# A change to a kernel

A Trainium2 kernel in Tile. Each change is traced through the code before it is run; then its result is given, and at the end why.

## The reference

~~~python
import numpy as np
import jax
import jax.numpy as jnp
def _softmax(x, axis=-1):
    return jax.nn.softmax(x, axis=axis)
def _gelu(x):
    return jax.nn.gelu(x, approximate=True)
def _silu(x):
    return jax.nn.silu(x)
def _sigmoid(x):
    return jax.nn.sigmoid(x)
def _layernorm(x, axis=-1, eps=1e-05):
    m = jnp.mean(x, axis=axis, keepdims=True)
    v = jnp.var(x, axis=axis, keepdims=True)
    return (x - m) / jnp.sqrt(v + eps)
def _scatter_add(tgt, idx, src, axis=0):
    return tgt.at[idx].add(src)
def _segment_sum(src, seg, n):
    return jax.ops.segment_sum(src, seg, n)
kernel_name = 'mk_gnn_preln_d2_gnn_r8_844b83'
def setup_inputs(seed: int=0):
    np.random.seed(seed)
    _w = jnp.asarray
    def _rec_inputs():
        import jax
        import jax.numpy as jnp
        _gk = jax.random.key(seed)
        x = -0.0002117 + 1 * jax.random.normal(jax.random.fold_in(_gk, 1), (6250, 512), jnp.float32)
        src = jax.random.randint(jax.random.fold_in(_gk, 2), (100000,), 0, 6250, jnp.int32)
        dst = jnp.minimum((6250 * jax.random.uniform(jax.random.fold_in(_gk, 3), (100000,)) ** 2.0).astype(jnp.int32), 49999)
        _o = jnp.argsort(dst, stable=True)
        src = src[_o]
        dst = dst[_o]
        edge_attr_8 = jax.random.uniform(jax.random.fold_in(_gk, 13), (100000, 8), jnp.float32, 0.0, 1)
        return (x, src, dst, edge_attr_8)
    x, src, dst, edge_attr_8 = _rec_inputs()
    def _L0_gnn_setup():
        import jax, jax.numpy as jnp
        import numpy as np
        N = 6250
        E = 100000
        IN_DIM = 512
        OUT_DIM = 64
        NUM_HEADS = 8
        NEG_SLOPE = 0.2
        key = jax.random.key(seed)
        ks = jax.random.split(key, 8)
        feat = jax.random.normal(ks[0], (N, IN_DIM), dtype=jnp.float32)
        dist = jax.random.uniform(ks[1], (E, NUM_HEADS), dtype=jnp.float32)
        src = jax.random.randint(ks[2], (E,), 0, N, dtype=jnp.int32)
        dst = jax.random.randint(ks[3], (E,), 0, N, dtype=jnp.int32)
        W = jax.random.normal(ks[4], (NUM_HEADS * OUT_DIM, IN_DIM), dtype=jnp.float32) / np.sqrt(IN_DIM)
        b = jax.random.normal(ks[5], (NUM_HEADS * OUT_DIM,), dtype=jnp.float32) * 0.01
        w_att_src = jax.random.normal(ks[6], (NUM_HEADS, OUT_DIM), dtype=jnp.float32)
        w_att_dst = jax.random.normal(ks[7], (NUM_HEADS, OUT_DIM), dtype=jnp.float32)
        return {'feat': feat, 'dist': dist, 'src': src, 'dst': dst, 'W': W, 'b': b, 'w_att_src': w_att_src, 'w_att_dst': w_att_dst}
    _L0_gnn_all = _L0_gnn_setup()
    _L0_gnn_in = {k: v for k, v in _L0_gnn_all.items() if k in ('W', 'b', 'w_att_src', 'w_att_dst')}
    del _L0_gnn_all
    def _L1_gnn_setup():
        import jax, jax.numpy as jnp
        import numpy as np
        N_NODES = 1250
        N_EDGES = 20000
        IN_DIM = 512
        OUT_DIM = 512
        LN_EPS = 1e-05
        key = jax.random.key(seed)
        k_x, k_src, k_ws, k_wn = jax.random.split(key, 4)
        x = jax.random.normal(k_x, (N_NODES, IN_DIM), dtype=jnp.float32)
        edge_src = jax.random.randint(k_src, (N_EDGES,), 0, N_NODES, dtype=jnp.int32)
        edge_dst = jnp.repeat(jnp.arange(N_NODES, dtype=jnp.int32), N_EDGES // N_NODES)
        deg = jnp.full((N_NODES,), float(N_EDGES // N_NODES), dtype=jnp.float32)
        scale = 1.0 / np.sqrt(IN_DIM)
        W_self = jax.random.normal(k_ws, (OUT_DIM, IN_DIM), dtype=jnp.float32) * scale
        W_neigh = jax.random.normal(k_wn, (OUT_DIM, IN_DIM), dtype=jnp.float32) * scale
        bias = jnp.zeros((OUT_DIM,), dtype=jnp.float32)
        gamma = jnp.ones((OUT_DIM,), dtype=jnp.float32)
        beta = jnp.zeros((OUT_DIM,), dtype=jnp.float32)
        return {'x': x, 'edge_src': edge_src, 'edge_dst': edge_dst, 'deg': deg, 'W_self': W_self, 'W_neigh': W_neigh, 'bias': bias, 'gamma': gamma, 'beta': beta}
    _L1_gnn_all = _L1_gnn_setup()
    _L1_gnn_in = {k: v for k, v in _L1_gnn_all.items() if k in ('W_self', 'W_neigh', 'bias', 'gamma', 'beta')}
    del _L1_gnn_all
    return {'x': x, 'src': src, 'dst': dst, 'edge_attr_8': edge_attr_8, 'L0_gnn_W': _L0_gnn_in['W'], 'L0_gnn_b': _L0_gnn_in['b'], 'L0_gnn_w_att_src': _L0_gnn_in['w_att_src'], 'L0_gnn_w_att_dst': _L0_gnn_in['w_att_dst'], 'L1_gnn_W_self': _L1_gnn_in['W_self'], 'L1_gnn_W_neigh': _L1_gnn_in['W_neigh'], 'L1_gnn_bias': _L1_gnn_in['bias'], 'L1_gnn_gamma': _L1_gnn_in['gamma'], 'L1_gnn_beta': _L1_gnn_in['beta']}
def reference(x, src, dst, edge_attr_8, L0_gnn_W, L0_gnn_b, L0_gnn_w_att_src, L0_gnn_w_att_dst, L1_gnn_W_self, L1_gnn_W_neigh, L1_gnn_bias, L1_gnn_gamma, L1_gnn_beta):
    import jax
    import jax.numpy as jnp
    def _L0_gnn_ref(feat, dist, src, dst, W, b, w_att_src, w_att_dst):
        import jax, jax.numpy as jnp
        import numpy as np
        N = 6250
        E = 100000
        IN_DIM = 512
        OUT_DIM = 64
        NUM_HEADS = 8
        NEG_SLOPE = 0.2
        h = jax.nn.leaky_relu(feat @ W.T + b, negative_slope=NEG_SLOPE)
        h = h.reshape(N, NUM_HEADS, OUT_DIM)
        e_src = jnp.sum(h * w_att_src, axis=-1)
        e_dst = jnp.sum(h * w_att_dst, axis=-1)
        e = jax.nn.leaky_relu(e_src[src] + e_dst[dst], negative_slope=NEG_SLOPE)
        m = jax.ops.segment_max(e, dst, num_segments=N)
        ex = jnp.exp(e - m[dst])
        s = jax.ops.segment_sum(ex, dst, num_segments=N)
        a = ex / s[dst] * dist
        msg = h[src] * a[:, :, None]
        out = jax.ops.segment_sum(msg, dst, num_segments=N)
        return out.reshape(N, NUM_HEADS * OUT_DIM)
    def _L1_gnn_ref(x, edge_src, edge_dst, deg, W_self, W_neigh, bias, gamma, beta):
        import jax, jax.numpy as jnp
        import numpy as np
        N_NODES = 1250
        N_EDGES = 20000
        IN_DIM = 512
        OUT_DIM = 512
        LN_EPS = 1e-05
        n = x.shape[0]
        h_self = jnp.einsum('nd,od->no', x, W_self)
        neigh_sum = jax.ops.segment_sum(x[edge_src], edge_dst, num_segments=n)
        neigh_mean = neigh_sum / jnp.maximum(deg, 1.0)[:, None]
        h_neigh = jnp.einsum('nd,od->no', neigh_mean, W_neigh)
        h = h_self + h_neigh + bias
        mu = jnp.mean(h, axis=-1, keepdims=True)
        var = jnp.mean(jnp.square(h - mu), axis=-1, keepdims=True)
        h = (h - mu) * jax.lax.rsqrt(var + LN_EPS)
        return h * gamma + beta
    deg = jnp.maximum(jax.ops.segment_sum(jnp.ones(dst.shape, jnp.float32), dst, num_segments=6250), 1.0)
    h = jnp.maximum(_layernorm(x, axis=-1), 0.0)
    x = x + _L0_gnn_ref(h, edge_attr_8, src, dst, L0_gnn_W, L0_gnn_b, L0_gnn_w_att_src, L0_gnn_w_att_dst)
    h = jnp.maximum(_layernorm(x, axis=-1), 0.0)
    x = x + _L1_gnn_ref(h, src, dst, deg, L1_gnn_W_self, L1_gnn_W_neigh, L1_gnn_bias, L1_gnn_gamma, L1_gnn_beta)
    return x
_drawn_inputs = setup_inputs
def setup_inputs(seed=0):
    import zlib
    import numpy as np
    out = dict(_drawn_inputs(seed))
    spreads = {'L1_gnn_bias': (0.0, 0.1), 'L1_gnn_gamma': (1.0, 0.2), 'L1_gnn_beta': (0.0, 0.1)}
    factors = {'L0_gnn_b': 8.0}
    for name, (base, spread) in spreads.items():
        noise = np.random.default_rng([zlib.crc32(name.encode()), seed]).standard_normal(out[name].shape)
        drawn = base * np.exp(spread * noise) if base else spread * noise
        out[name] = jnp.asarray(drawn.astype(out[name].dtype))
    for name, factor in factors.items():
        out[name] = (out[name] * factor).astype(out[name].dtype)
    return out
~~~

## The kernel

This version passes the check below. Parts that the changes do not touch are left out, as marked.

~~~python
from contextlib import ExitStack
import concourse.bass as bass
import concourse.tile as tile
from concourse import mybir
from concourse.bass import ds
from concourse._compat import with_exitstack
FT = mybir.dt.float32
FR = mybir.dt.float32r
I32 = mybir.dt.int32
AF = mybir.ActivationFunctionType
OP = mybir.AluOpType
AX = mybir.AxisListType
N, D, E, H = 6250, 512, 100000, 8
NT = 49
NP = 57 * 128
SPARE = 49
NQ = 4
NL = 196
ES = NL * 128
T = 3
NW = 66
M = 64
LA = 2
NB = 4
KR = 9
PADE = E + 25440
PADROW = NP - 1
S0, SA_, SB = 9, 6, 7
SLOT = {S0 + SB * a + b: a * SA_ + b for a in range(10) for b in range(SA_) if S0 + SB * a + b < NW}
TS = 6
# ... lines 31 to 36 stand in the diff
BIG = 1.0e38
EPS = 1e-5
@with_exitstack
def gnn_kernel(ctx, tc, x, srcp, dstp, attrp, wt0, b0, wsrc, wdst, wts, wtn, bias1, gamma1, beta1, out):
    nc = tc.nc
    V, A, G, S, P = nc.vector, nc.scalar, nc.gpsimd, nc.sync, nc.tensor
    order = ExitStack()
# ... lines 44 to 50 stand in the diff
    acc1_d = dram("acc1_d", [NP, D])
    h1_d = dram("h1_d", [NP, D])
    con = ctx.enter_context(tc.tile_pool(name="con", bufs=1))
    m_ = [0]
    ps = ctx.enter_context(tc.tile_pool(name="ps", bufs=1, space=bass.MemoryType.PSUM))
    def bank(tag, bufs=1):
        if tag == "m":
            m_[0] ^= 1
            tag, bufs = ("b", "f")[m_[0]], 1
        return ps.tile([128, 512], FT, name="ps_" + tag, tag=tag, bufs=bufs)
    w_ = [0]
    def bank_w():
        w_[0] = (w_[0] + 1) % 3
        return bank("c") if w_[0] == 2 else bank("w", 2)
    def step(gen):
        return next(gen, None)
    pro = ExitStack()
    wp = pro.enter_context(tc.tile_pool(name="wp", bufs=1))
    A.preload_act_table_set("natural_log_exp_and_others")
    jp = wp.tile([128, 128], I32, name="jp")
    G.iota(jp, pattern=[[1, 128]], base=0, channel_multiplier=-1)
    ident = con.tile([128, 128], FT, name="ident")
    V.tensor_scalar(ident, jp, 0.0, None, op0=OP.is_equal)
    iota = con.tile([128, 256], FT, name="iota")
    G.iota(iota, pattern=[[1, 256]], base=0, channel_multiplier=0, allow_small_or_imprecise_dtypes=True)
    kj = con.tile([128, 128], FT, name="kj")
    V.tensor_scalar(kj, jp, -1.0, None, op0=OP.mult)
    V.memset(kj[0:64, 64:128], 999.0)
    V.memset(kj[64:128, 0:64], 999.0)
    ones = wp.tile([128, 128], FT, name="ones")
    V.memset(ones, 1.0)
    diag = con.tile([128, H + 1], FT, name="diag")
    V.tensor_reduce(diag[:, 0:H], ident[:, 0:NQ * H].rearrange("p (q c) -> p c q", q=NQ), axis=AX.X, op=OP.add)
    V.tensor_copy(diag[:, H:H + 1], diag[:, 0:1])
    qm = con.tile([128, NQ], FT, name="qm")
    V.tensor_reduce(qm, ident[:, 0:NQ * H].rearrange("p (q c) -> p q c", q=NQ), axis=AX.X, op=OP.add)
    rhsf = []
    for i in range(2):
        t_ = con.tile([128, H + 1], FT, name=f"rhsf{i}")
        V.tensor_copy(t_, diag)
        rhsf.append(t_)
    exs = []
    for i in range(2):
        t_ = con.tile([128, T, NQ, H + 1], FT, name=f"ex{i}")
        V.memset(t_, 1.0)
        exs.append(t_)
    edb = []
    for i in range(6):
        t_ = con.tile([128, NQ * H], FT, name=f"edb{i}")
        G.memset(t_, 0.0)
        edb.append(t_)
    slc = con.tile([128, NS + 1, 12], FT, name="slc")
    pcol = con.tile([128, 1], FT, name="pcol")
    V.tensor_scalar(pcol, jp[:, 0:1], -1.0, None, op0=OP.mult)
    def pad_rows():
        zrow = wp.tile([128, D + 16], FT, name="zrow")
        G.memset(zrow, 0.0)
        a, n = divmod(NP - N, 128)
        for acc, w in ((acc0_d, AW), (acc1_d, D)):
            for i in range(a):
                S.dma_start(acc[N + i * 128:N + i * 128 + 128, :], zrow[:, 0:w])
                yield
            S.dma_start(acc[N + a * 128:NP, :], zrow[:n, 0:w])
        S.dma_start(pen_d[:, ES:ES + 128], zrow[0:NQ * H, 0:128])
    ones2 = con.tile([2, 128], FR, name="ones2")
    V.tensor_copy(ones2, ones[0:2, :])
    def load_rows(tmp, src, eng=A):
        b2 = tmp.tile([128, D], FT, name="tmp_b")[0:2]
        eng.dma_start(b2, bass.AP(tensor=src.tensor, offset=src.offset, ap=[[0, 2], [1, D]]))
        return b2
    def split_rows(keep, tmp, b2, name, eng=V):
        hi = tmp.tile([128, D], FR, name="tmp_hi")[0:2]
        eng.tensor_copy(hi, b2)
        lo = tmp.tile([128, D], FT, name="tmp_lo")[0:2]
        eng.tensor_tensor(out=lo, in0=b2, in1=hi.bitcast(FT), op=OP.subtract)
        eng.tensor_scalar(b2, hi.bitcast(FT), ident[0:2, 0:1], None, op0=OP.mult)
        rows = keep.tile([2, D], FR, name=name + "_rows")
        eng.tensor_scalar(lo, lo, ident[0:2, 1:2], None, op0=OP.mult)
        eng.tensor_tensor(out=rows, in0=lo, in1=b2, op=OP.add)
        return rows
# ... lines 131 to 172 left out
    dpool = pro.enter_context(tc.tile_pool(name="dpool", bufs=2))
# ... lines 174 to 194 left out
    S.dma_start(bqi, bass.AP(tensor=dstp.tensor, offset=dstp.offset + 1 + E // 4, ap=[[0, 128], [E // 4, 3]]),
                allow_slow_non_contiguous=True)
# ... lines 197 to 275 left out
    def i_pen():
        pen = ip.tile([98, NQ, 2, 128], FT, name="pen_n")
        G.tensor_tensor(out=pen, in0=dnnf, in1=dppf, op=OP.subtract)
        yield
        yield
        G.tensor_scalar(pen, pen, 0.0, -BIG, op0=OP.is_gt, op1=OP.mult)
# ... lines 282 to 313 left out
    def i_rel():
        w = NW - 1
        for q in range(NQ):
            p_, q2 = divmod(q, 2)
            G.tensor_tensor(out=dsr[:, 0:w, p_, :, q2], in0=dstt[:, q, 0:w * T].rearrange("p (w j) -> p w j", j=T),
                            in1=bbs[:, q, 0:w].unsqueeze(2).to_broadcast([128, w, T]), op=OP.subtract)
            G.tensor_tensor(out=dsr[:, w, p_, 0:1, q2], in0=dstt[:, q, w * T:w * T + 1], in1=bbs[:, q, w:w + 1],
# ... lines 321 to 342 left out
    def i_slot1():
        G.iota(sl_at, pattern=[[SB, 10], [1, SA_]], base=S0, channel_multiplier=0, allow_small_or_imprecise_dtypes=True)
        G.iota(spare, pattern=[[0, 16], [1, 8]], base=SPARE, channel_multiplier=0, allow_small_or_imprecise_dtypes=True)
# ... lines 346 to 373 left out
        V.tensor_scalar(late, pcol[0:R], float(NT), 1000.0, op0=OP.is_ge, op1=OP.mult)
# ... lines 375 to 426 left out
    def i_flag():
# ... lines 428 to 452 left out
        V.tensor_scalar(f[:, 4:5], sl["tm"][0:1, NT - 1:NT], float(NS), None, op0=OP.is_ge)
# ... lines 454 to 459 left out
        V.tensor_reduce(f[:, 6:7], f[:, 0:6], axis=AX.X, op=OP.max)
        V.tensor_copy(flag, f[:, 6:7])
        yield
    spare = ip.tile([128, 128], FT, name="spare")
    oh2 = ip.tile([R, 128], FT, name="oh2")
    sl_at = ip.tile([128, 10 * SA_], FT, name="sl_at")
    def tables():
        for f in (i_convert, i_count, i_starts, i_load, i_float):
            yield from f()
        for f in range(2):
            yield from i_turn(dnnf, dstt, f)
        for f in (i_base, i_spread):
            yield from f()
        for f in range(2):
            yield from i_turn(snf, idx, f)
        for f in (i_pen, i_attr, i_rel, i_shift, i_slot1, i_slot2, i_slot3, i_flag):
            yield from f()
    def by_act(t):
        return sizes[where[t][0]] == 5 and where[t][1] >= SPLIT
    def stats(t):
        g, i = where[t]
        n = sizes[g]
        if i == 0:
            mvg[g] = [dpool.tile([128, 5, 2], FT, name=n_) for n_ in ("mv", "av")[0:1 + (n == 5)]]
        mv, av = mvg[g][0], mvg[g][-1]
        if by_act(t):
            junk = dpool.tile([128, D], FT, name="junk_a", bufs=1)
            A.activation(junk, xg[g][:, i], AF.Copy, scale=-1.0 / D, accum_out=av[:, i, 0:1])
            A.activation(junk, xg[g][:, i], AF.Square, bias=av[:, i, 0:1], accum_out=av[:, i, 1:2])
        else:
            s6 = dpool.tile([128, 6], FT, name="s6")
            V.bn_stats(s6, xg[g][:, i])
            V.bn_aggr(mv[:, i], s6)
        if i == n - 1:
            work.append(scales(g))
    def scales(g):
        mv, av, n = mvg[g][0], mvg.pop(g)[-1], sizes[g]
        if by_act(first[g] + n - 1):
            for c, f in ((0, -1.0), (1, 1.0 / D)):
                V.tensor_scalar(mv[:, SPLIT:n, c], av[:, SPLIT:n, c], f, None, op0=OP.mult)
                yield
        rsg[g] = yield from rstd_of(dpool, mv[:, 0:n, 1], 5, "pr", n=n)
        nbg[g] = dpool.tile([128, 5], FT, name="nbg")
        V.scalar_tensor_tensor(nbg[g][:, 0:n], mv[:, 0:n, 0], -1.0, rsg[g][:, 0:n], op0=OP.mult, op1=OP.mult)
    def product(pt, hi, lo, whi_, wlo_, last, stop=False):
        for k in range(4):
            for a_, w_ in ((hi, whi_), (hi, wlo_), (lo, whi_)):
                P.matmul(pt, a_[:, k], w_[:, k], start=not last[0], stop=stop and k == 3 and w_ is whi_ and a_ is lo)
                last[0] = True
    def norm(t):
        g, i = where[t]
        st["hn", t] = hn = dpool.tile([128, D], FT, name="hn")
        A.activation(hn, xg[g][:, i], AF.Identity, scale=rsg[g][:, i:i + 1], bias=nbg[g][:, i:i + 1])
    def turn(t):
        hn = st.pop(("hn", t))
        pt = bank("tb"[t % 2])
        for k in range(4):
            P.transpose(pt[:, k * 128:k * 128 + 128], hn[:, k * 128:k * 128 + 128], ident)
        hi = dpool.tile([128, 4, 128], FR, name="hi", bufs=4)
        A.activation(hi.rearrange("p k n -> p (k n)"), pt, AF.Relu)
        lo = dpool.tile([128, 4, 128], FR, name="lo", bufs=4)
        V.scalar_tensor_tensor(lo.rearrange("p k n -> p (k n)"), pt, 0.0, hi.rearrange("p k n -> p (k n)").bitcast(FT),
                               op0=OP.max, op1=OP.subtract)
        st["hl", t] = (hi, lo)
    def multiply(t):
        hi, lo = st.pop(("hl", t))
        pm = bank_w()
        last = [False]
        product(pm, hi, lo, whi, wlo, last)
        P.matmul(pm, ones2, brow0, start=False, stop=True)
        st["pm", t] = pm
    def mult(t):
        pm = st.pop(("pm", t))
        raw = dpool.tile([128, D], FT, name="raw")
        A.activation(raw, pm, AF.Copy)
        hr = dpool.tile([128, RW + H], FT, name="hr", bufs=5)
        V.scalar_tensor_tensor(hr[:, 0:D], raw, 0.2, raw, op0=OP.mult, op1=OP.max)
        pr = dpool.tile([128, 2, D], FT, name="pr", bufs=3)
        (G if t < NT - 2 else V).tensor_tensor(out=pr, in0=hr[:, None, 0:D].to_broadcast([128, 2, D]), in1=watt, op=OP.mult)
        st["pr", t] = (pr, hr)
# ... lines 540 to 546 stand in the diff
            pass
    work = []
    tb, pads = tables(), pad_rows()
    def fill(n):
        while work and n:
            try:
                next(work[0])
                n -= 1
            except StopIteration:
                work.pop(0)
    brow0 = split_rows(wp, tmp, b0_2, "b0", G)
    stats(0)
    fill(99)
    norm(0)
    for t in range(1, 4):
        stats(t)
    whi, wlo = split_weight(wp, raw0, "w0")
    turn(0)
    fill(99)
    norm(1)
    multiply(0)
    for t in range(4, 7):
        stats(t)
    turn(1)
    load_x(4)
    norm(2)
    fill(99)
    mult(0)
    LEAD = 10
    seen = 7
    for t in range(NT):
        if t + 3 < NT:
            norm(t + 3)
            g, i = where[t + 3]
            if i == sizes[g] - 1 and g + 4 < len(sizes):
                load_x(g + 4)
        if t + 2 < NT:
            turn(t + 2)
        fill(3)
        if 2 <= t < NT:
            heads(t - 2)
        fill(3)
        if 0 < t < NT:
            multiply(t)
            mult(t)
            if t >= NT - 2:
                heads(t)
        for _ in range(3 if t == 0 else 2):
            if seen < min(NT, t + LEAD) and where[seen][0] in xg:
                stats(seen)
                seen += 1
        fill(3 if t else 99)
        if t > 5:
            step(pads)
        if 1 <= t < NT - 3:
            step(tb)
        if t % 2 and 30 <= t < NT - 3:
            step(tb)
    for _ in tb:
        pass
    dbg = getattr(tc, "dbg", None)
    if dbg:
        dbg(locals())
    pro.close()
    cb = bank("c")
    c_iota, c_kj, c_aa, c_rec = cb[:, 0:M], cb[:, M:M + 128], cb[:, 192:384], cb[:, 384:384 + H + 1]
    V.tensor_copy(c_iota, iota[:, 0:M])
    V.tensor_copy(c_kj, kj)
    kp = ctx.enter_context(tc.tile_pool(name="kp", bufs=1))
    keep = kp.tile([128, LATES + 1, D], FT, name="keep")
    lay0 = ExitStack()
    gp = lay0.enter_context(tc.tile_pool(name="gp", bufs=1))
    penb = [gp.tile([NQ * H, T * 128 + 1], FT, name=f"penb{i}") for i in range(4)]
    gbuf = gp.tile([128, NB, NQ, T, RW], FT, name="gbuf")
    lp = lay0.enter_context(tc.tile_pool(name="lp", bufs=2))
    GT, ES_, OHs, OHTs, PEN, AT, ZP, E_, PB, ET, MF, MR, NX, EX, AA, WS, WC, CS, FP, FD, RS, F9, SA, AP_ = ({} for _ in range(24))
    breg = {}
    def njof(k):
        return T if k < NW - 1 else 1
    def base(k, q):
        k -= k % GRP[q]
        if (k, q) not in breg:
            breg[k, q] = S.value_load(btab[0:1, q, k:k + 1], min_val=0, max_val=N - M)
        return breg[k, q]
    def gather(k):
        GT[k] = g_ = gbuf[:, k % NB]
        tiles = [(q, j) for q in range(NQ) for j in range(njof(k))]
        if k >= NW - 3:
# ... lines 635 to 641 stand in the diff
        if kk == CH - 3 + h // 4 and (k < 0 or (c + 1) * CH < NW):
            c += 1
            nt = min(CH * T, NL - c * CH * T)
            if h == 0:
                AT[c] = lp.tile([128, H, NQ * CH * T], FT, name="at")
                AT.pop(c - 2, None)
            av = AN[c].rearrange("t (e h) -> t h e", h=H)
            AP_[h] = pv = bank("sf"[(k - 1) % 2])[:, 0:4 * NQ * nt].rearrange("p (h t) -> p h t", h=4)
            for i in range(4):
                P.transpose(pv[:, i], av[0:NQ * nt, h + i], ident[0:NQ * nt, 0:NQ * nt])
            if h:
                AN.pop(c)
    def attr_copy(k, h):
        if h in AP_:
            pv = AP_.pop(h)
            A.activation(AT[k // CH + 1][:, h:h + 4, 0:pv.shape[2]], pv, AF.Copy)
    def ed_tile(k, p):
        return edb[k // GRP[1] % 3 if p == 0 else 3 + k % 3]
    def load_edges(k):
        n = njof(k) * 128
        for p in range(2):
            if p == 0 and k % GRP[1]:
                continue
            eb = ed_tile(k, p)
            for q2 in range(2):
                S.dma_start(eb[64 * q2:64 * q2 + 64, (2 * p + q2) * H:(2 * p + q2 + 1) * H], ed_d[ds(base(k, 2 * p + q2), M), :])
        PEN[k] = pn = penb[k % 4]
        S.dma_start(pn[:, 0:n + 1], pen_d[:, k * T * 128:k * T * 128 + n + 1])
    def onehot(k, bufs=5):
        nj = njof(k)
        OHs[k] = oh = lp.tile([128, 2, T, 2, M], FT, name="oh", bufs=bufs)
        if nj == T:
            V.tensor_tensor(out=oh.rearrange("p a j b n -> p (a j b) n"),
                            in0=c_iota[:, None, :].to_broadcast([128, 4 * T, M]),
                            in1=dsr[:, k].rearrange("p a j b -> p (a j b)").unsqueeze(2).to_broadcast([128, 4 * T, M]),
                            op=OP.is_equal)
        else:
            for p in range(2):
                V.tensor_tensor(out=oh[:, p, 0], in0=c_iota[:, None, :].to_broadcast([128, 2, M]),
                                in1=dsr[:, k, p, 0, :].unsqueeze(2).to_broadcast([128, 2, M]), op=OP.is_equal)
    def carry_sel(k, dt=FT):
        CS[k] = cs = lp.tile([128, 2, 128], dt, name="cs")
        V.tensor_tensor(out=cs, in0=c_kj[:, None, :].to_broadcast([128, 2, 128]),
                        in1=shp[:, :, k:k + 1].to_broadcast([128, 2, 128]), op=OP.is_equal)
    def front_turn(k, p):
        if p == 0:
            OHTs[k] = lp.tile([128, 2, T * 128], FT, name="oht")
        FP[k, p] = pt = bank("t")
        for j in range(njof(k)):
            P.transpose(pt[:, j * 128:j * 128 + 128], OHs[k][:, p, j].rearrange("e b n -> e (b n)"), ident)
    def front_copy(k, p):
        n = njof(k) * 128
        A.activation(OHTs[k][:, p, 0:n], FP.pop((k, p))[:, 0:n], AF.Copy)
    def front_dst(k):
        n = njof(k) * 128
        oht = OHTs.pop(k)
        ZP[k] = z = bank("z")
        for p in range(2):
            P.matmul(z[0:NQ * H, 0:n], ed_tile(k, p), oht[:, p, 0:n], start=(p == 0), stop=False, skip_group_check=True)
    def soft_src(k):
        z, es = ZP[k], ES_.pop(k)
        for j in range(njof(k)):
            P.matmul(z[0:NQ * H, j * 128:j * 128 + 128], es[:, j], ident, start=False, stop=True,
                     skip_group_check=True)
    def soft_pick(k):
        nj = njof(k)
        ES_[k] = es = lp.tile([128, T, NQ * H], FT, name="es")
        A.activation(es[:, 0:nj].rearrange("p j (q h) -> p j q h", q=NQ),
                     GT[k][:, :, 0:nj, D:RW].rearrange("p q j h -> p j q h"), AF.Copy)
    def soft_copy(k):
        n = njof(k) * 128
        E_[k] = e = lp.tile([NQ * H, T * 128], FT, name="e")
        A.activation(e[:, 0:n], ZP[k][0:NQ * H, 0:n], AF.Copy)
    def max_before(k):
        n = njof(k) * 128
        MF[k] = mf = lp.tile([NQ * H, T * 128], FT, name="mf")
        V.tensor_tensor_scan(mf[:, 0:n], PEN[k][:, 0:n], ZP.pop(k)[0:NQ * H, 0:n],
                             ms[0:NQ * H] if k == 0 else MF[k - 1][:, T * 128 - 1:T * 128], op0=OP.add, op1=OP.max)
    def max_ahead(k):
        n = min(LA, njof(k)) * 128
# ... lines 722 to 804 left out
    def message(k, p, i):
        if i < njof(k) - (njof(k) == T and not (p and k in IDLE)):
            eng = G if p and i and k in IDLE else V
# ... lines 808 to 825 left out
    def add_up(k, p, j):
        if j >= njof(k):
            return
        oh, ex, g_ = OHs[k], EX[k], GT[k]
# ... lines 830 to 834 left out
        for q2 in range(2):
            r = slice(64 * q2, 64 * q2 + 64)
            P.matmul(w[r, :], oh[:, p, j, q2], g_[:, 2 * p + q2, j, 0:D], start=(j == 0), stop=False, skip_group_check=True)
# ... lines 838 to 1001 left out
    def late_mult(i):
# ... lines 1003 to 1007 left out
        else:
            step(residual(LATE[i], sa, keep[:, i], (G, G)))
    def late_add(i):
        (V if i in (0, 1, 3, 6) else G).tensor_tensor(out=keep[:, i], in0=keep[:, i], in1=late_sa[:, i, 0:D], op=OP.add)
# ... lines 1012 to 1057 left out
    def gather1(k):
        for p in range(2):
            GT[k, p] = g_ = g1.tile([128, 2, T, D], FT, name="g")
            for j in range(njof(k)):
                for q2 in range(2):
                    c = k * T + j
                    G.indirect_dma_start(out=g_[:, q2, j, :], out_offset=None, in_=h1_d[0:NT * 128, :],
# ... lines 1065 to 1183 left out
    def slot1_run(s):
# ... lines 1185 to 1219 left out
        eng = G if LATE[0] - 2 <= s < LATE[0] else V
# ... lines 1221 to 1244 left out
    def late_beta(i):
        G.tensor_tensor(out=LT[i]["sx"], in0=LT[i]["sx"], in1=gb[:, 1], op=OP.add)
# ... lines 1247 to 1292 left out
    def late_end(i):
        v = LT.pop(i)
        (V if i == NLATE - 1 else G).tensor_tensor(out=v["y"], in0=v["y"], in1=gb[:, 0], op=OP.mult)
        (V if i > 2 else G).tensor_tensor(out=v["y"], in0=v["y"], in1=v["sx"], op=OP.add)
# ... lines 1297 to 1402 left out
    with tc.If(fv > 0):
        NE = -(-E // 128)
        mx_d = dram("mx_d", [NT * 128, H])
# ... lines 1406 to 1409 left out
        with tc.For_i(0, NT * 128, 128) as r:
# ... lines 1411 to 1413 left out
        def fetch(dest, table, ix):
            G.indirect_dma_start(out=dest, out_offset=None, in_=table,
                                 in_offset=bass.IndirectOffsetOnAxis(ap=ix, axis=0))
        def put(table, ix, src):
            G.indirect_dma_start(out=table, out_offset=bass.IndirectOffsetOnAxis(ap=ix, axis=0), in_=src, in_offset=None)
        def ends(r):
# ... lines 1420 to 1422 left out
            V.tensor_scalar(ix[:, 1:2], ix[:, 1:2], NT * 128 - 1, None, op0=OP.min)
# ... lines 1424 to 1430 left out
        def logit(ix):
            hg = lp.tile([128, RW], FT, name="ghg")
            fetch(hg, h0_d, ix[:, 0:1])
            e = lp.tile([128, H], FT, name="ge")
            fetch(e, ed_d, ix[:, 1:2])
            V.tensor_tensor(out=e, in0=e, in1=hg[:, D:RW], op=OP.add)
# ... lines 1437 to 1481 left out
        with tc.For_i(0, NT * 128, 128) as r:
# ... lines 1483 to 1489 left out
        with tc.For_i(0, NT * 128, 128) as r:
# ... lines 1491 to 1524 left out
~~~

## The check

Each version is built for the chip and then run in the instruction-level simulator with its race detector on. The run must end, and the outputs must be finite and agree with the reference within bounds. A version can fail by a data race, a semaphore race, a deadlock, NaN or inf, wrong values, a read of memory that it has not written, or a refusal by the build. The simulator fills memory that was never written with NaN and refuses most reads of bytes that still belong to an earlier tile. Tile gives a tile its slot at its first write; tiles of one tag take their slots in the order in which the code first writes them, while other ready work may be reordered; a deadlock over slots is found when the kernel is built.

## Change 1, to the kernel above

~~~diff
--- before.py
+++ after.py
@@ -31,6 +31,7 @@
 LATES = 7
 NS = len(SLOT) + TS
 RW = 520
+RP = 640
 AW = 521
 GRP = (4, 2, 1, 1)
 CH = 10
@@ -44,7 +45,7 @@
     order.enter_context(tc.manual_schedule())
     def dram(name, shape, dt=FT):
         return nc.dram_tensor(name, shape, dt, kind="Internal").ap()
-    h0_d = dram("h0_d", [NT * 128, RW])
+    h0_d = dram("h0_d", [NT * 128, RP])
     ed_d = dram("ed_d", [NT * 128, H])
     pen_d = dram("pen_d", [NQ * H, ES + 128])
     acc0_d = dram("acc0_d", [NP, AW])
@@ -540,7 +541,7 @@
     def heads(t):
         pr, hr = st.pop(("pr", t))
         V.tensor_reduce(hr[:, D:RW + H], pr.rearrange("p a (h d) -> p (a h) d", d=64), axis=AX.X, op=OP.add)
-        S.dma_start(h0_d[t * 128:(t + 1) * 128, :], hr[:, 0:RW])
+        S.dma_start(h0_d[t * 128:(t + 1) * 128, 0:RW], hr[:, 0:RW])
         S.dma_start(ed_d[t * 128:(t + 1) * 128, :], hr[:, RW:RW + H])
     def run(gen):
         for _ in gen:
@@ -635,7 +636,7 @@
             tiles.sort(key=lambda t: t[1])
         for q, j in tiles:
             c = k * T + j
-            G.indirect_dma_start(out=g_[:, q, j, :], out_offset=None, in_=h0_d,
+            G.indirect_dma_start(out=g_[:, q, j, :], out_offset=None, in_=h0_d.rearrange('n (a b) -> (n a) b', b=128),
                                  in_offset=bass.IndirectOffsetOnAxis(ap=idx[:, q, c:c + 1], axis=0))
     def attr_turn(k, h):
         c, kk = divmod(k, CH)
~~~

### Trace

1. Hunks in order.
   - The constant `RP = 640` is added.
   - `h0_d` grows from [6272, 520] to [6272, 640], fp32, in DRAM.
   - `heads` writes columns `0:RW` (0 to 519) of each h0_d row; the source is still `hr[:, 0:RW]`.
   - `gather` passes h0_d seen as `(n a) b` with b=128, shape [31360, 128]. The destination `g_[:, q, j, :]` and the index `idx[:, q, c:c + 1]` keep their form.
   - No SBUF tile, PSUM bank, pool tag or semaphore is named in any hunk.

2. Space. h0_d takes 6272 × 640 × 4 = 16,056,320 bytes against 13,045,760 before. It is an Internal DRAM tensor, and a NeuronCore pair has 24 GiB of HBM. SBUF does not change. This closes on the size.

3. The write in `heads`. For t=0 it covers rows 0 to 127; for t=24, rows 3072 to 3199; for t=48, rows 6144 to 6271. Each row takes 520 floats, and both sides are [128, 520]. In flat elements, node n lands at n × 640 to n × 640 + 519. Is anything else written into n × 640 + 520 to + 639? `pad_rows` writes acc0_d, acc1_d and pen_d only. The other printed uses of h0_d are reads: `gather` and `fetch(hg, h0_d, ix[:, 0:1])`. So 120 floats of every row stay unwritten as far as the printed lines show.

4. The view. 640 = 5 × 128, so the rearrange is legal, and the view's row r starts at flat element 128 × r. Node n therefore starts at view row 5n. Axis 0 now steps 128 elements where it stepped 520 before.

5. Is the index scaled by 5? The diff touches no line that fills `idx`. `i_turn(snf, idx, f)` fills it from the source numbers, in a part left out. In the passing code the same index picked row n of a 520-wide table, so it holds n, in 0 to 6249. A scaled index would have read past 6272 rows there. No printed line multiplies it by 5, so the gather starts at 128n, not 640n.

6. Trips by hand, with a run as long as the destination, 520 floats.
   - n=0: flat 0 to 519, node 0, right by luck.
   - n=1: flat 128 to 647. This holds node 0 columns 128 to 519, then the unwritten 520 to 639, then eight floats of node 1.
   - n=4: flat 512 to 1031, again across 520 to 639.
   - n=5: flat 640 to 1159, which is node 1, finite but wrong.
   - n=3125: flat 400,000 to 400,519, node 625.
   - n=6249: flat 799,872 to 800,391, below the total of 4,014,080, so nothing is out of bounds.

   Only n divisible by 5 avoids the gap. About four fifths of the 100,000 random sources pull in unwritten floats.

7. Where do those floats go? `soft_pick` copies `GT[k][:, :, 0:nj, D:RW]` into `es`, and `add_up` multiplies `g_[:, 2 * p + q2, j, 0:D]`. For n=1 the gap lands at gathered columns 392 to 511, inside the features. For n=4 it lands at 8 to 127. For these n the last eight columns hold another node's features. NaN in the features goes straight into the matmul sums.

8. Could the build refuse first? The destination has 520 elements per index and the view's row has 128. Whether the builder compares these counts is not printed, and the Trainium skill does not say. The `fetch(hg, h0_d, ...)` in the guarded branch has 520 against 640, the same open point. There the axis stride is 640, so a run of 520 would be the right data. A refusal stays possible but does not follow from a printed line.

9. Ordering. The gather still names the tensor that `heads` wrote, and the view covers all of it. The code that attaches the dependency is not printed, and the hunk changes only the AP's shape. No new race follows from these lines. The DRAM operand is legal for a GpSimd indirect DMA.

10. Weighing. The certain fault is the index unit: 128 elements per step for rows 640 apart. Its first effect is the layer 0 gather reading columns 520 to 639 of h0_d, which nobody writes; NaN downstream and wrong finite values come after. A build refusal over the unequal row lengths is the main alternative. The forecast is a failure on a read of never-written memory in the first gathers.

Verdict before the run: it reads memory that it has not written, or goes out of bounds (chance of passing: 3 in 100).

### Result

The version produced NaN or inf.

~~~text
NonfiniteError: h0_d has 12360 nan elements, 18.56971153846154% of the runs that the gather moves
~~~

## Trying a fix

Steps 4 to 6 found this: unscaled indices step 128 floats over rows 640 apart. The 12360 NaN elements are 103 gaps of 120 floats, and 18.5697% of 128 × 520 = 66,560 moved. The gather needs row step 640; scaling `idx` could disturb its left-out uses.

~~~diff
--- before.py
+++ after.py
@@ -637,5 +637,5 @@
         for q, j in tiles:
             c = k * T + j
-            G.indirect_dma_start(out=g_[:, q, j, :], out_offset=None, in_=h0_d.rearrange('n (a b) -> (n a) b', b=128),
+            G.indirect_dma_start(out=g_[:, q, j, :], out_offset=None, in_=h0_d,
                                  in_offset=bass.IndirectOffsetOnAxis(ap=idx[:, q, c:c + 1], axis=0))
     def attr_turn(k, h):
~~~

With `in_=h0_d` an index n starts at 640n and the 520-float destination ends at column 519, so the gap is not read. The failing version already built `fetch(hg, h0_d, ...)` with the same 520 against 640, and the message shows run lengths following the destination. The padded rows and the sliced store stay. No SBUF or PSUM space is added. A left-out full-width use of `h0_d` is the remaining risk. Chance of passing: 90 in 100.

The patched version passed the check.

The run confirms that the gather with `in_=h0_d` passes the check and that a 520-float destination against a 640-float row is accepted; the patched version was not run on a chip. It cures the fault by taking whole rows as the unit of `idx`. It gives up the 128-float view, and keeps the 640-float rows and the sliced store. `fetch(hg, h0_d, ix[:, 0:1])` already uses the whole rows. That scaling `idx` could disturb other uses rests on left-out lines.

## Why change 1 failed

The rule is that an indirect gather starts at the index times the view's row stride, so the index must count that view's rows. It is inferred from the passing gather and borne out by the runs. Before the change, one `h0_d` row was one node and was exactly as wide as the run, and `heads` wrote all of it.

By the same arithmetic a chip would fetch wrong nodes and unwritten HBM bytes, so its result would be harmed too; not run.

The trace in hindsight. Steps 4 to 6 decided it, and they hold.

Step 7 is false in "For these n the last eight columns hold another node's features". For n=1 columns 512 to 519 are flat 640 to 647, node 1's own first eight features. Of the two, only n=4 (flat 1024 to 1031, node 1) takes them from another node.

Step 1 is false as worded in "No SBUF tile, PSUM bank, pool tag or semaphore is named in any hunk": the hunks name the SBUF tiles `hr`, `g_` and `idx`, and only leave their use unchanged.

Step 8's doubt is settled: the build accepted 520 floats against a 128-wide row, and in the patched version's gather against a 640-wide one. The check met the NaN at the gather itself, ahead of the downstream sums of step 7. Step 5 rested on the left-out filling of `idx`, inferred from the passing gather; the failing count and the patched version's pass support it.

To carry over. When a change reshapes the table of an indirect DMA, multiply the unchanged index by the new stride of the indexed axis and compare it with where the writer puts that row. When rows are padded, check whether a gathered run can reach padding that nobody writes.
